# A change to a kernel

A Trainium2 kernel in raw Bass for eight cores. Each change is traced through the code before it is run; then its result is given, and at the end why.

## The inputs

From the reference program:

~~~python
kernel_name = 'mk_sandwich_d1_jaxref_1024_98165c'
def setup_inputs(seed: int = 0):
    np.random.seed(seed)
    _w = jnp.asarray
    def _L0_attn_setup():
        import jax, jax.numpy as jnp
        import numpy as np
        DIM = 1024
        STATE_DIM = 256
        SEL_HIDDEN = 512
        BATCH = 4
        SEQ = 4096
        key = jax.random.key(seed)
        ks = jax.random.split(key, 6)
        x = jax.random.normal(ks[0], (BATCH, SEQ, DIM), dtype=jnp.float32)
        W_in = jax.random.normal(ks[1], (STATE_DIM, DIM), dtype=jnp.float32) / np.sqrt(DIM)
        W_sel_in = jax.random.normal(ks[2], (SEL_HIDDEN, DIM), dtype=jnp.float32) / np.sqrt(DIM)
        W_sel_out = jax.random.normal(ks[3], (4 * STATE_DIM, SEL_HIDDEN), dtype=jnp.float32) / np.sqrt(SEL_HIDDEN)
        W_out = jax.random.normal(ks[4], (DIM, STATE_DIM), dtype=jnp.float32) / np.sqrt(STATE_DIM)
        d_param = jnp.ones((STATE_DIM,), dtype=jnp.float32)
        return {'x': x, 'W_in': W_in, 'W_sel_in': W_sel_in, 'W_sel_out': W_sel_out, 'W_out': W_out, 'd_param': d_param}
    _L0_attn_in = _L0_attn_setup()
    def _L0_ffn_setup():
        import jax, jax.numpy as jnp
        import numpy as np
        B, S, D_MODEL, D_HIDDEN = (4, 2048, 1024, 4096)
        def act_quant(x):
            scale = 127.0 / jnp.clip(jnp.max(jnp.abs(x), axis=-1, keepdims=True), 1e-05)
            return jnp.clip(jnp.round(x * scale), -128, 127) / scale
        def weight_quant(w):
            scale = 1.0 / jnp.clip(jnp.mean(jnp.abs(w)), 1e-05)
            return jnp.clip(jnp.round(w * scale), -1, 1) / scale
        def bit_linear(x, w):
            xq = x + jax.lax.stop_gradient(act_quant(x) - x)
            wq = w + jax.lax.stop_gradient(weight_quant(w) - w)
            return jnp.einsum('bsd,hd->bsh', xq, wq)
        def depthwise_conv1d(x_bcl, w, b):
            y = jax.lax.conv_general_dilated(x_bcl, w, window_strides=(1,), padding=[(1, 1)], dimension_numbers=('NCH', 'OIH', 'NCH'), feature_group_count=x_bcl.shape[1])
            return y + b[None, :, None]
        key = jax.random.key(seed)
        ks = jax.random.split(key, 5)
        lim1 = 1.0 / np.sqrt(D_MODEL)
        lim2 = 1.0 / np.sqrt(D_HIDDEN)
        limc = 1.0 / np.sqrt(3.0)
        return {'x': jax.random.normal(ks[0], (B, S, D_MODEL), dtype=jnp.float32), 'w1': jax.random.uniform(ks[1], (D_HIDDEN, D_MODEL), jnp.float32, -lim1, lim1), 'conv_w': jax.random.uniform(ks[2], (D_HIDDEN, 1, 3), jnp.float32, -limc, limc), 'conv_b': jax.random.uniform(ks[3], (D_HIDDEN,), jnp.float32, -limc, limc), 'w2': jax.random.uniform(ks[4], (D_MODEL, D_HIDDEN), jnp.float32, -lim2, lim2)}
    _L0_ffn_in = _L0_ffn_setup()
    _d = {
        "L0_attn_x": _L0_attn_in["x"],
        "L0_attn_W_in": _L0_attn_in["W_in"],
        "L0_attn_W_sel_in": _L0_attn_in["W_sel_in"],
        "L0_attn_W_sel_out": _L0_attn_in["W_sel_out"],
        "L0_attn_W_out": _L0_attn_in["W_out"],
        "L0_attn_d_param": _L0_attn_in["d_param"],
        "L0_ffn_w1": _L0_ffn_in["w1"],
        "L0_ffn_conv_w": _L0_ffn_in["conv_w"],
        "L0_ffn_conv_b": _L0_ffn_in["conv_b"],
        "L0_ffn_w2": _L0_ffn_in["w2"],
    }
    _x0 = _d["L0_attn_x"]
    _d["L0_attn_x"] = jax.random.normal(jax.random.fold_in(jax.random.key(seed), 1), (8, 4096, 1024), dtype=_x0.dtype)
    del _x0
    return _d
~~~

## The kernel

This version passes the check below. Parts that the changes do not touch are left out, as marked.

~~~python
import numpy as np
import concourse.bass as bass
import concourse.mybir as mybir
from contextlib import ExitStack
from concourse.bass_utils import run_bass_kernel_spmd
from concourse.alu_op_type import AluOpType as OP
F32 = mybir.dt.float32
BF16 = mybir.dt.bfloat16
F8 = mybir.dt.float8e4
I16 = mybir.dt.int16
AF = mybir.ActivationFunctionType
AX = mybir.AxisListType.X
D = 1024
T_TOK = 4096
# ... lines 15 to 17 left out
EPS = 1e-5
RC = 12582912.0
NG = 32
NB = 16
NF = 8
NXS = 11
# ... lines 24 to 26 left out
ORDER = ([(0, p) for p in range(32)] + [(2, p) for p in range(3)]
         + [t_ for p in range(29) for t_ in ((1, p), (2, p + 3))]
         + [(1, p) for p in range(29, 32)] + [(3, p) for p in range(32)])
NK = len(ORDER)
N_SUM = [sum(h in (0, 2) for h, _ in ORDER[:k + 1]) for k in range(NK)]
# ... lines 32 to 34 left out
    for H in range(NG + 7):
# ... lines 36 to 45 left out
PLACES = places()
def build_program():
    nc = bass.Bass("TRN2", target_bir_lowering=False)
    x_h = nc.dram_tensor("x", [T_TOK, D], F32, kind="ExternalInput").ap()
# ... lines 50 to 52 left out
    woutT_h = nc.dram_tensor("woutT", [128, 2 * D], F32, kind="ExternalInput").ap()
    w1T_h = nc.dram_tensor("w1T", [128, 8 * HD], F32, kind="ExternalInput").ap()
    w2T_h = nc.dram_tensor("w2T", [128, 32 * D], F32, kind="ExternalInput").ap()
    dp_h = nc.dram_tensor("dp", [128, 2], F32, kind="ExternalInput").ap()
# ... lines 57 to 63 stand in the diff
        at = place[0]
        place[0] = at + (cols * size[dt] + 31) // 32 * 32
        return nc.alloc_sbuf_tensor_at(name, [128, cols], dt, offset=at)
# ... lines 67 to 70 left out
    identb = sb("identb", 128, BF16)
    ones = sb("ones", 128, F32)
    dp2 = sb("dp2", 2, F32)
    cwt = sb("cwt", 96, F32)
    cbt = sb("cbt", 32, F32)
# ... lines 76 to 87 stand in the diff
    wsoT = sb("wsoT_b", 4 * D, BF16)
    woutT = sb("woutT_b", 2 * D, BF16)
    xinT = [sb("xinT%d" % k, 8 * 256, BF16) for k in range(2)]
    place[0] = both_end + 32 * 1024
# ... lines 92 to 98 stand in the diff
    ad = sb("ad", 1024, F32)
# ... lines 100 to 110 stand in the diff
    assert place[0] <= w2q_at + 32 * D
    place[0] = both_end
    h4 = sb("h4", NH4 * 512, BF16)
    xqT = [xqT0, sb("xqT1", 4096, BF16)]
# ... lines 115 to 117 left out
    acc = sb("acc", 1024, BF16)
# ... lines 119 to 131 stand in the diff
    def cols(name, n):
        if name not in sm_at:
            sm_at[name] = (sum(w for _, w in sm_at.values()), n)
        at, w = sm_at[name]
        assert w == n and at + w <= 256
        return sm[:, at:at + n]
    st_ = ExitStack()
    with st_:
        sem = lambda name: st_.enter_context(nc.semaphore(name))
        ps = lambda name, n: st_.enter_context(nc.psum_tensor(name, [128, n], F32))
        d_w = [sem("d_w%d" % k) for k in range(4)]
        d_small = [sem("d_small%d" % k) for k in range(3)]
        d_x = [sem("d_x%d" % k) for k in range(NXS)]
        d_x2 = [sem("d_x2_%d" % k) for k in range(NXS)]
# ... lines 146 to 152 stand in the diff
        v_wo = sem("v_wo")
        a_wo = sem("a_wo")
        a_abs = sem("a_abs")
# ... lines 156 to 159 left out
        v_mean = sem("v_mean")
# ... lines 161 to 167 stand in the diff
        p_u = sem("p_u")
        p_sel = sem("p_sel")
        a_u = sem("a_u")
# ... lines 171 to 177 left out
        v_ch = sem("v_ch")
# ... lines 179 to 181 left out
        v_st2 = sem("v_st2")
# ... lines 183 to 188 stand in the diff
        g_r3 = sem("g_r3")
        v_mab = sem("v_mab")
        v_inv = sem("v_inv")
        v_a1 = sem("v_a1")
        a_k = sem("a_k")
# ... lines 194 to 203 stand in the diff
        g_sv = sem("g_sv")
# ... lines 205 to 218 left out
        v_bc2 = sem("v_bc2")
# ... lines 220 to 223 left out
        v_fs = sem("v_fs")
# ... lines 225 to 231 stand in the diff
        pF = ps("pF", 2048)
        pO = ps("pO", 1024)
        pT0 = ps("pT0", 512)
        pT1 = ps("pT1", 512)
        pT0b = pT0.ap().bitcast(BF16).rearrange("p (k t) -> p k t", k=8)
        pT1b = pT1.ap().bitcast(BF16).rearrange("p (k t) -> p k t", k=8)
# ... lines 238 to 242 left out
        cw3 = cwt.ap().rearrange("p (c j) -> p c j", j=3)
# ... lines 244 to 249 stand in the diff
            gs, gk, gq = (g if g is not None and g < 4 else None for g in (gs, gk, gq))
            bu_ = in_range((H - 3) // 2, NB) if H % 2 == 1 else None
            bg = in_range((H - 4) // 2, NB) if H % 2 == 0 else None
# ... lines 253 to 268 left out
        def rows(G):
            if G == 0:
                return 1, 128, 0
            if G == NG:
                return 0, 1, T_TOK - 1
            return 0, 128, 128 * G - 1
# ... lines 275 to 278 left out
        with nc.Block() as block:
            @block.sync
            def _(sy):
# ... lines 282 to 288 stand in the diff
                    if g >= NG:
                        return
                    old = g - NXS
# ... lines 292 to 299 stand in the diff
                    while issued[0] < min(upto, NK):
                        k = issued[0]
                        h, p = ORDER[k]
                        S_, s, _ = stage(k)
# ... lines 304 to 307 left out
                        if k == 99:
                            sy.wait_ge(v_xq, 4)
                        src = w1T_h if h < 2 else w2T_h
                        sy.dma_start(out=S_[:, :], in_=src[:, D * p:D * (p + 1)]).then_inc(s, 16)
                        issued[0] += 1
                def weight_step(k):
                    if k < NK:
                        stage_weights(k + 8 if k < 88 else 100 if k < 96 else k + 4)
                load_x(0)
                load_x(1)
                stage_weights(4)
                for H in range(NG + 7):
                    load_x(H + 2)
# ... lines 321 to 371 stand in the diff
            def _(v):
                v.wait_ge(g_set, 1)
# ... lines 374 to 380 stand in the diff
                    v.wait_ge(v_wo, 2 * n + 1)
                    v.tensor_scalar(c, c, -1.0 / D, None, OP.mult).then_inc(v_wo, 1)
                def ln1_stats(g):
                    X, both = slot(g), cols("bn1_%d" % (g % 2), 12)
                    v.wait_ge(d_x[g % NXS], 16 * (g // NXS + 1))
                    if g >= 2:
                        v.wait_ge(v_st1, g - 1)
# ... lines 388 to 394 stand in the diff
                    if b >= 2:
                        v.wait_ge(p_sel, b - 1)
                    v.wait_ge(p_t1, g + 1)
                    v.tensor_copy(dst, pT0b[:, :, :]).then_inc(v_t1, 1)
                def recur(b):
# ... lines 400 to 406 left out
                    v.scalar_tensor_tensor(ad[:, 512:1024], ad[:, 512:1024], 1.0, u[:, :],
                                           OP.add, OP.mult).then_inc(v_du, 1)
                    v.wait_ge(v_du, b + 1)
                    for n in range(2):
                        init = 0.0 if b == 0 else ho[:, 256 * n + 255:256 * n + 256]
                        v.tensor_tensor_scan(
# ... lines 413 to 427 stand in the diff
                    if g:
# ... lines 429 to 431 left out
                    v.bn_stats(raw[:, 6:12], pO[:, 512:1024]).then_inc(v_raw2, 1)
                    v.wait_ge(v_raw2, g + 1)
                    v.bn_aggr(mv, raw).then_inc(v_st2, 1)
                def out_res(g):
# ... lines 436 to 449 stand in the diff
                                                for n in ("mx", "r3", "mab", "inv", "a1", "g1")]
                    v.wait_ge(g_r3, g + 1)
                    v.wait_ge(v_mx, g + 1)
                    v.tensor_scalar(mab, mx, r3, 1e-5, OP.mult, OP.max).then_inc(v_mab, 1)
                    v.wait_ge(v_mab, g + 1)
                    v.reciprocal(inv, mab).then_inc(v_inv, 1)
# ... lines 456 to 466 stand in the diff
                        i = ORDER[k][0] // 2
                        v.wait_ge(a_abs, 32 * (i + 1))
                        v.reduce_sum(wsum[:, 64 * i + 32:64 * i + 33], wsum[:, 64 * i:64 * i + 32],
                                     AX).then_inc(v_wsum, 1)
                def mean_end(i):
# ... lines 472 to 476 left out
                    if i == 0:
                        v.wait_ge(d_small[1], 16)
                        v.wait_ge(v_mean, 2)
                        v.tensor_scalar(cwt[:, :], cwt[:, :], wcons[:, 0:1], None, OP.mult).then_inc(v_mean, 1)
                for H in range(NG + 7):
# ... lines 482 to 489 stand in the diff
                        out_stats(go)
# ... lines 491 to 497 stand in the diff
                        ln3_fin(gs)
                    if ("H", H, "b") in PLACES:
                        weight_step(PLACES[("H", H, "b")])
                    if br is not None:
                        recur(br)
                    if go is not None:
                        out_res(go)
# ... lines 505 to 517 stand in the diff
                    if old >= 0:
                        v.wait_ge(p_w2, 32 * (old // 32) + 24 + (old % 32) // 4 + 1)
                    v.wait_ge(g_re, n // 4 + 1)
                    v.wait_ge(a_ev, n + 1)
                    v.tensor_scalar(h43[:, ring(n), :], hp3[:, n % 8, 0:512], cwt[:, 3 * c:3 * c + 1],
                                    cbt[:, c:c + 1], OP.mult, OP.add).then_inc(v_ts, 1)
# ... lines 524 to 589 left out
                def last_hidden():
# ... lines 591 to 617 left out
                    v.tensor_scalar(hxq[:, :], X0, -RC, None, OP.add).then_inc(v_l, 1)
                for n in range(NW + 32 + LAG + 8):
                    m = n - 32 - LAG
                    f1, s1 = n // 32, n % 32
                    gq, r = 4 + n // 8, n % 8
# ... lines 623 to 634 stand in the diff
                    if 0 <= cv < NW:
# ... lines 636 to 644 left out
                    if s1 == 2 and 1 <= f1 <= NF:
                        absmax_halves(f1 - 1)
                    if s1 == 3 and 1 <= f1 <= NF:
# ... lines 648 to 654 stand in the diff
                        last_hidden()
# ... lines 656 to 672 stand in the diff
                        a.wait_ge(v_du, b - 1)
                    a.wait_ge(p_u, b + 1)
                    a.activation(u_sb[b % 2][:, :], pT1[:, :], AF.Identity).then_inc(a_u, 1)
# ... lines 676 to 680 left out
                def bc_ev(b):
                    if b:
                        a.wait_ge(v_ch, b)
                    a.wait_ge(p_bc, b + 1)
                    a.activation(bcg[:, :], pF[:, 0:1024], AF.Tanh).then_inc(a_bc, 1)
                def ad_ev(b):
                    if b:
# ... lines 688 to 714 stand in the diff
                        h, p = ORDER[k - 1]
# ... lines 716 to 718 left out
                        a.activation(wq[:, D * p:D * (p + 1)], kw[r % 2][:, :], AF.Sign, bias=nrc,
                                     saturate=False).then_inc(a_sgn, 1)
                    if k < NK and ORDER[k][0] in (0, 2):
# ... lines 722 to 741 stand in the diff
                        u_ev(bu_)
                    if bg is not None:
# ... lines 744 to 748 left out
                    if ("H", H, "c") in PLACES:
                        weight_step(PLACES[("H", H, "c")], H)
                    if bu_ is not None:
# ... lines 752 to 757 stand in the diff
                    a.wait_ge(d_x2[k], 16 * len(range(k, NG, NXS)))
# ... lines 759 to 777 left out
                def fin_apply(G):
# ... lines 779 to 782 left out
                    a.activation(yev[G % 2][0:np_, :], pairW2[G % 2][0:np_, :], AF.Identity,
                                 bias=cols("bF%d" % (G % 2), 1)[0:np_, :],
                                 scale=cols("rF%d" % (G % 2), 1)[0:np_, :]).then_inc(a_fa, 1)
                for n in range(NW + 32 + LAG + 8):
                    m = n - 32 - LAG
                    gq, r = 4 + n // 8, n % 8
# ... lines 789 to 792 left out
                    if n < NW:
# ... lines 794 to 804 stand in the diff
# ... lines 805 to 810 left out
            def _(t):
                def ln1_T(g, H):
                    if g == 0:
                        t.wait_ge(v_set, 1)
                    else:
                        t.wait_ge(v_t1, g)
                    if 0 <= H - 10 < 4:
                        t.wait_ge(a_t2, H - 9)
                    if H in n_mean:
                        t.wait_ge(v_mean, 3 * n_mean[H] + 1)
                    t.wait_ge(a_xn, g + 1)
# ... lines 822 to 828 stand in the diff
                    i.then_inc(p_t2, 1)
                def usel_mm(b):
                    xT = xinT[b % 2]
                    if b == 0:
                        t.wait_ge(d_w[0], 16)
                    else:
                        t.wait_ge(a_u, b)
                    t.wait_ge(v_t1, 2 * b + 2)
# ... lines 837 to 890 left out
                for H in range(NG + 7):
                    gT, go, gs, gk, gq, bu_, bg, br = steps(H)
                    if go is not None:
                        out_mm(go)
                    if gT is not None:
# ... lines 896 to 902 stand in the diff
                        usel_mm(bu_)
                    if bg is not None:
                        gates_mm(bg)
# ... lines 906 to 921 stand in the diff
                    f, c = n // 32, n % 32
                    xT = xqT[f % 2].ap().rearrange("p (g k t) -> p g k t", g=4, k=8)
                    if c == 0:
                        t.wait_ge(a_t2, 4 * f + 4)
                    if n >= 2:
                        t.wait_ge(a_ev, n - 1)
                    for k in range(8):
                        i = t.matmul(bankW1[n % 2], w1q[:, HD * k + 128 * c:HD * k + 128 * (c + 1)],
                                     xT[:, :, k, :], start=(k == 0), stop=(k == 7))
                    i.then_inc(p_w1, 1)
                def w2_mm(m):
                    f, g, j = m // 32, (m % 32) // 8, m % 8
                    G = m // 8
# ... lines 935 to 947 left out
                for n in range(NW + 32 + LAG + 8):
                    m = n - 32 - LAG
                    f1, s1 = n // 32, n % 32
                    gq, r = 4 + n // 8, n % 8
                    if n < NW:
                        w1_mm(n)
                    if s1 == 3 and 1 <= f1 <= NF:
# ... lines 955 to 958 left out
                        for g in range(4):
                            i = t.transpose(pT0b[:, g, :], amax[:, 128 * g:128 * (g + 1)], identb[:, :])
                        i.then_inc(p_am, 1)
                    if s1 == 4 and 1 <= f1 <= NF:
                        f = f1 - 1
                        s2 = cols("sc2_%d" % (f % 2), 4)
                        t.wait_ge(v_sc, f + 1)
                        t.wait_ge(a_t2, min(4 * f + 8, NG))
                        for g in range(4):
                            i = t.matmul(pT1[:, 128 * g:128 * (g + 1)], s2[:, g:g + 1].to_broadcast([128, 128]),
                                         identf[:, :], start=True, stop=True)
# ... lines 970 to 972 left out
                    if m == NW:
# ... lines 974 to 976 left out
                        for c in range(32):
                            for jj in range(2):
                                i = t.matmul(pb[0:1, 512 * jj:512 * (jj + 1)], hxq[:, c:c + 1],
                                             w2q[:, D * c + 512 * jj:D * c + 512 * (jj + 1)],
                                             start=(c == 0), stop=(c == 31))
                        i.then_inc(p_w2, 1)
                    if gq < NG and r == 5:
# ... lines 984 to 990 stand in the diff
                        t.matmul(pT0[0:1, 0:128], cols("mxx", 1), identf[:, :], start=True,
                                 stop=True).then_inc(p_l, 1)
                        t.wait_ge(v_bc2, NF - 1)
# ... lines 994 to 997 left out
            def _(g):
                g.memset(consts[:, 0:1], RC)
# ... lines 1000 to 1030 stand in the diff
                    g.tensor_scalar(e2, mv[:, 1:2], EPS, None, OP.add).then_inc(g_e2, 1)
                    g.wait_ge(g_e2, i + 1)
                    g.tensor_tensor(r2, e2, nhalf, OP.pow).then_inc(g_r2, 1)
# ... lines 1034 to 1039 left out
                def weight_step(k):
# ... lines 1041 to 1043 left out
                    S_, s, landed = stage(k)
# ... lines 1045 to 1053 left out
                    g.tensor_scalar(kw[r % 2][:, :], S_[:, :], wcons[:, h:h + 1], rcc,
                                    OP.mult, OP.add).then_inc(g_rnd, 1)
                for H in range(NG + 7):
                    gT, go, gs, gk, gq, bu_, bg, br = steps(H)
                    if H < NG:
# ... lines 1059 to 1066 stand in the diff
                        ln3_chain(gs)
                    for pos in "bcd":
                        if ("H", H, pos) in PLACES:
# ... lines 1070 to 1087 left out
                def fin_chain(G):
                    np_ = 1 if G == NG else 128
# ... lines 1090 to 1118 stand in the diff
                    if n < NW and n % 4 == 0:
# ... lines 1120 to 1122 left out
                    if ("n", n) in PLACES:
                        weight_step(PLACES[("n", n)])
                    if n < NW and n % 4 == 3:
# ... lines 1126 to 1135 stand in the diff
    def fm(w, nchunk):
# ... lines 1137 to 1170 left out
~~~

## The check

Each version is built for the chip and then run in the instruction-level simulator with its race detector on. The run must end, and the outputs must be finite and agree with the reference within bounds. A version can fail by a data race, a semaphore race, a deadlock, NaN or inf, wrong values, a read of memory that it has not written, or a refusal by the build. The simulator fills memory that was never written with NaN and refuses most reads of bytes that still belong to an earlier tile. The race detector takes semaphore waits and drains, with what follows from them, as order. Queue order serves between TensorE's matmuls and transposes, except in the row-tile case below; on another engine it does not order a compute instruction's write after an earlier compute instruction's read, whatever the distance. It also counts as data races, when nothing orders them, two engines on one PSUM bank and 32-partition quadrant, reads included; two matmuls from different row tiles of one tiling mode into one bank and quadrant; and two Pool instructions in which different Q7 cores both read or both write the same 16 partitions, the cores being counted from each operand's start partition. A wait on an engine's compute instruction covers its earlier compute instructions. Most reads of SBUF or PSUM bytes last written under another tensor's name are refused, padding included.

## Change 1, to the kernel above

~~~diff
--- before.py
+++ after.py
@@ -57,7 +57,6 @@
     cw_h = nc.dram_tensor("cw", [128, 96], F32, kind="ExternalInput").ap()
     cb_h = nc.dram_tensor("cb", [128, 32], F32, kind="ExternalInput").ap()
     out_h = nc.dram_tensor("out", [T_TOK, D], F32, kind="ExternalOutput").ap()
-    x2_h = nc.dram_tensor("x2c", [T_TOK, D], F32, kind="Internal").ap()
     place = [(nc.sbuf_base + 31) // 32 * 32]
     size = {F32: 4, BF16: 2, F8: 1}
     def sb(name, cols, dt):
@@ -76,12 +75,11 @@
     wcons = sb("wcons", 4, F32)
     consts = sb("consts", 8, F32)
     wsum = sb("wsum", 128, F32)
-    nmean = sb("nmean", NG + 2, F32)
-    meanS = sb("meanS", NG + 1, F32)
+    mv1 = sb("mv1", 2 * NG, F32)
     sm = sb("sm", 256, F32)
     xqT0 = sb("xqT0", 4096, BF16)
-    shift = sb("shift", 128, F32)
-    wrap = sb("wrap", 128, F32)
+    x2q = [sb("x2q%d" % k, D, F32) for k in range(2)]
+    xqm = sb("xqm", D, BF16)
     both_end = place[0]
     winT = sb("winT_b", 8 * NST, BF16)
     wselT = sb("wselT_b", 8 * SEL, BF16)
@@ -92,7 +90,7 @@
     kw = [sb("kw%d" % k, D, F32) for k in range(2)]
     stgC = [sb("stgC%d" % k, D, F32) for k in range(4)]
     assert place[0] <= both_end + NH4 * 1024
-    xs = [sb("xs%d" % k, D + 2, F32) for k in range(NXS)]
+    xs = [sb("xs%d" % k, D, F32) for k in range(NXS)]
     xn = [sb("xn%d" % k, D, BF16) for k in range(2)]
     selh = sb("selh", 4 * 256, BF16)
     u_sb = [sb("u_sb%d" % k, 512, BF16) for k in range(2)]
@@ -100,11 +98,7 @@
     bcg = sb("bcg", 1024, BF16)
     bu = sb("bu", 512, F32)
     hsc = [sb("hsc%d" % k, 512, F32) for k in range(2)]
-    ch = sb("ch", 512, F32)
     ysb = [sb("ysb%d" % k, 512, BF16) for k in range(2)]
-    kqA = stgC[3]
-    xqmA = sb("xqmA", D, BF16)
-    junk = sb("junk", D, BF16)
     a_end = place[0]
     place[0] = w2q_at
     stg = [sb("stg%d" % k, D, F32) for k in range(8)]
@@ -119,13 +113,9 @@
     mag = sb("mag", 1024, BF16)
     amax = sb("amax", 512, BF16)
     bc2 = [sb("bc2_%d" % k, 512, BF16) for k in range(2)]
-    x2q = [sb("x2q%d" % k, D, F32) for k in range(2)]
-    xqmB = sb("xqmB", D, BF16)
-    junkB = sb("junkB", D, BF16)
     hx = sb("hx", 64, F32)
     hxq = sb("hxq", 32, BF16)
     yev = [sb("yev%d" % k, D, F32) for k in range(2)]
-    x2r = [sb("x2r%d" % k, D, F32) for k in range(2)]
     b_end = place[0]
     assert max(a_end, b_end) <= nc.sbuf_usable_end, (a_end, b_end, nc.sbuf_usable_end)
     sm_at = {}
@@ -146,7 +136,6 @@
         d_stg = [sem("d_stg%d" % k) for k in range(8)]
         d_stgC = [sem("d_stgC%d" % k) for k in range(4)]
         d_xq = [sem("d_xq%d" % k) for k in range(2)]
-        d_xr = [sem("d_xr%d" % k) for k in range(2)]
         d_out = [sem("d_out%d" % k) for k in range(2)]
         g_set = sem("g_set")
         v_set = sem("v_set")
@@ -161,7 +150,8 @@
         v_raw1 = sem("v_raw1")
         v_st1 = sem("v_st1")
         g_e1 = sem("g_e1")
-        g_c = sem("g_c")
+        g_r1 = sem("g_r1")
+        g_b1 = sem("g_b1")
         a_xn = sem("a_xn")
         p_t1 = sem("p_t1")
         v_t1 = sem("v_t1")
@@ -183,6 +173,7 @@
         g_e2 = sem("g_e2")
         g_r2 = sem("g_r2")
         v_x2 = sem("v_x2")
+        v_cen = sem("v_cen")
         v_mx = sem("v_mx")
         a_sq = sem("a_sq")
         g_e3 = sem("g_e3")
@@ -194,10 +185,7 @@
         v_xq = sem("v_xq")
         p_t2 = sem("p_t2")
         a_t2 = sem("a_t2")
-        p_mS = sem("p_mS")
-        v_mS = sem("v_mS")
         g_z = sem("g_z")
-        v_z = sem("v_z")
         p_w1 = sem("p_w1")
         a_ev = sem("a_ev")
         g_re = sem("g_re")
@@ -225,7 +213,6 @@
         g_f = sem("g_f")
         g_fc = sem("g_fc")
         a_fa = sem("a_fa")
-        g_fo = sem("g_fo")
         v_l = sem("v_l")
         a_l = sem("a_l")
         p_l = sem("p_l")
@@ -244,6 +231,8 @@
         rcc, nhalf, nrc = consts[:, 0:1], consts[:, 1:2], consts[:, 3:4]
         one1 = ones[:, 0:1]
         slot = lambda g: xs[g % NXS]
+        xb = lambda g: x2q[g % 2 if g >= 4 else 0]
+        sq_out = lambda g: xqm if g >= 4 else x2q[1]
         in_range = lambda g, n: g if 0 <= g < n else None
         def steps(H):
             gT, go, gs, gk, gq = (in_range(H - d, NG) for d in (1, 6, 7, 8, 9))
@@ -282,7 +271,7 @@
                 sy.dma_start(out=dp2[:, :], in_=dp_h[:, :]).then_inc(d_small[0], 16)
                 sy.dma_start(out=cwt[:, :], in_=cw_h[:, :]).then_inc(d_small[1], 16)
                 sy.dma_start(out=cbt[:, :], in_=cb_h[:, :]).then_inc(d_small[2], 16)
-                sy.dma_start(out=kqA[:, :], in_=woutT_h[:, 0:D]).then_inc(d_w[3], 16)
+                sy.dma_start(out=kw[1][:, :], in_=woutT_h[:, 0:D]).then_inc(d_w[3], 16)
                 sy.wait_ge(d_w[3], 16)
                 sy.dma_start(out=kw[0][:, :], in_=woutT_h[:, D:2 * D]).then_inc(d_w[3], 16)
                 def load_x(g):
@@ -292,8 +281,8 @@
                     if old >= 0:
                         sy.wait_ge(d_x2[old % NXS], 16 * (old // NXS + 1))
                         if old < 4:
-                            sy.wait_ge(a_k, old + 1)
-                    sy.dma_start(out=slot(g)[:, 0:D], in_=x_h[128 * g:128 * (g + 1), :]).then_inc(
+                            sy.wait_ge(v_cen, old + 1)
+                    sy.dma_start(out=slot(g)[:, :], in_=x_h[128 * g:128 * (g + 1), :]).then_inc(
                         d_x[g % NXS], 16)
                 issued = [0]
                 def stage_weights(upto):
@@ -321,51 +310,29 @@
                     g = in_range(H - 7, NG)
                     if g is not None:
                         sy.wait_ge(v_x2, g + 1)
-                        sy.dma_start(out=x2_h[128 * g:128 * (g + 1), :], in_=slot(g)[:, 0:D]).then_inc(
+                        sy.dma_start(out=out_h[128 * g:128 * (g + 1), :], in_=slot(g)[:, :]).then_inc(
                             d_x2[g % NXS], 16)
                     for pos in "abcd":
                         if ("H", H, pos) in PLACES:
                             weight_step(PLACES[("H", H, pos)])
                 sy.wait_ge(v_x2, NG)
-                sy.wait_ge(a_t2, 4)
                 for k in range(NXS):
                     sy.wait_ge(d_x2[k], 16 * len(range(k, NG, NXS)))
                 def load_x2q(g):
                     if g < NG:
                         if g >= 6:
                             sy.wait_ge(v_xq, g - 1)
-                        sy.dma_start(out=x2q[g % 2][:, :], in_=x2_h[128 * g:128 * (g + 1), :]).then_inc(
+                        sy.dma_start(out=x2q[g % 2][:, :], in_=out_h[128 * g:128 * (g + 1), :]).then_inc(
                             d_xq[g % 2], 16)
-                def load_x2(G):
-                    if G > NG:
-                        return
-                    p0, p1, r0 = rows(G)
-                    if G >= 2:
-                        sy.wait_ge(g_fo, G - 1)
-                    else:
-                        sy.wait_ge(v_z, 1)
-                    sy.dma_start(out=x2r[G % 2][p0:p1, 0:D], in_=x2_h[r0:r0 + p1 - p0, :]).then_inc(
-                        d_xr[G % 2], 16)
-                def store(G):
-                    p0, p1, r0 = rows(G)
-                    sy.wait_ge(g_fo, G + 1)
-                    sy.dma_start(out=out_h[r0:r0 + p1 - p0, :], in_=yev[G % 2][p0:p1, :]).then_inc(
-                        d_out[G % 2], 16)
                 load_x2q(4)
                 load_x2q(5)
                 for n in range(NW + 32 + LAG + 8):
                     m = n - 32 - LAG
-                    if n % 8 == 3 and 4 + n // 8 < NG:
-                        load_x2q(4 + n // 8 + 2)
+                    gq, r = 4 + n // 8, n % 8
+                    if gq < NG and r == 5:
+                        load_x2q(gq + 2)
                     if ("n", n) in PLACES:
                         weight_step(PLACES[("n", n)])
-                    if n == 32:
-                        load_x2(0)
-                        load_x2(1)
-                    if m >= 11 and m % 8 == 3 and (m - 11) // 8 < NG:
-                        store((m - 11) // 8)
-                        load_x2((m - 11) // 8 + 2)
-                store(NG)
                 for k in range(2):
                     sy.wait_ge(d_out[k], 16 * len(range(k, NG + 1, 2)))
             @block.vector
@@ -374,7 +341,7 @@
                 v.tensor_copy(identb[:, :], identf[:, :]).then_inc(v_set, 1)
                 v.wait_ge(d_small[0], 16)
                 v.tensor_scalar_mul(dp2[:, :], dp2[:, :], 0.5).then_inc(v_set, 1)
-                for n, w in enumerate((kqA, kw[0])):
+                for n, w in enumerate((kw[1], kw[0])):
                     c = cols("wom%d" % n, 1)
                     v.wait_ge(d_w[3], 16 * (n + 1))
                     v.reduce_sum(c, w[:, :], AX).then_inc(v_wo, 1)
@@ -388,7 +355,7 @@
                     v.bn_stats(both[:, 0:6], X[:, 0:512])
                     v.bn_stats(both[:, 6:12], X[:, 512:1024]).then_inc(v_raw1, 1)
                     v.wait_ge(v_raw1, g + 1)
-                    v.bn_aggr(X[:, D:D + 2], both).then_inc(v_st1, 1)
+                    v.bn_aggr(mv1[:, 2 * g:2 * g + 2], both).then_inc(v_st1, 1)
                 def ln1_Tev(g):
                     b, s = g // 2, g % 2
                     dst = xinT[b % 2].ap().rearrange("p (k t) -> p k t", k=8)[:, :, 128 * s:128 * (s + 1)]
@@ -413,15 +380,15 @@
                             h[:, 256 * n:256 * (n + 1)], ad[:, 256 * n:256 * (n + 1)],
                             bu[:, 256 * n:256 * (n + 1)], init, OP.mult, OP.add).then_inc(v_scan, 1)
                     v.wait_ge(v_scan, 2 * b + 2)
-                    v.tensor_tensor(ch[:, :], bcg[:, 512:1024], h[:, :], OP.mult).then_inc(v_ch, 1)
+                    v.tensor_tensor(bu[:, :], bcg[:, 512:1024], h[:, :], OP.mult).then_inc(v_ch, 1)
                     if b == 0:
                         v.wait_ge(v_set, 2)
                     if b >= 2:
                         v.wait_ge(p_o, 2 * b - 2)
                     v.wait_ge(v_ch, b + 1)
-                    v.scalar_tensor_tensor(y[:, 0:256], ad[:, 512:768], dp2[:, 0:1], ch[:, 0:256],
+                    v.scalar_tensor_tensor(y[:, 0:256], ad[:, 512:768], dp2[:, 0:1], bu[:, 0:256],
                                            OP.mult, OP.add)
-                    v.scalar_tensor_tensor(y[:, 256:512], ad[:, 768:1024], dp2[:, 1:2], ch[:, 256:512],
+                    v.scalar_tensor_tensor(y[:, 256:512], ad[:, 768:1024], dp2[:, 1:2], bu[:, 256:512],
                                            OP.mult, OP.add).then_inc(v_y, 1)
                 def out_stats(g):
                     raw, mv = cols("bn2", 12), cols("m2_%d" % (g % 2), 2)
@@ -436,14 +403,21 @@
                     X = slot(g)
                     v.wait_ge(g_r2, g + 1)
                     v.wait_ge(a_xn, g + 1)
-                    v.scalar_tensor_tensor(X[:, 0:D], pO[:, :], cols("r2_%d" % (g % 2), 1), X[:, 0:D],
+                    v.scalar_tensor_tensor(X[:, :], pO[:, :], cols("r2_%d" % (g % 2), 1), X[:, :],
                                            OP.mult, OP.add).then_inc(v_x2, 1)
-                def ln3_max(g, src):
+                def ln3_center(g):
+                    X = xb(g)
                     if g < 4:
                         v.wait_ge(v_x2, g + 1)
+                        if g:
+                            v.wait_ge(v_xq, g)
                     else:
                         v.wait_ge(d_xq[g % 2], 16 * (g // 2 - 1))
-                    v.tensor_reduce(cols("mx%d" % (g % 2), 1), src[:, 0:D], AX, OP.max,
+                    v.tensor_scalar(X[:, :], (slot(g) if g < 4 else X)[:, :], mv1[:, 2 * g:2 * g + 1], None,
+                                    OP.subtract).then_inc(v_cen, 1)
+                def ln3_max(g):
+                    v.wait_ge(v_cen, g + 1)
+                    v.tensor_reduce(cols("mx%d" % (g % 2), 1), xb(g)[:, :], AX, OP.max,
                                     apply_absolute_value=True).then_inc(v_mx, 1)
                 def ln3_fin(g):
                     mx, r3, mab, inv, a1, g1 = [cols("%s%d" % (n, g % 2), 1)
@@ -456,11 +430,11 @@
                     v.tensor_scalar(g1, mab, 1.0 / 127.0, None, OP.mult)
                     v.wait_ge(v_inv, g + 1)
                     v.tensor_scalar(a1, r3, inv, 127.0, OP.mult, OP.mult).then_inc(v_a1, 1)
-                def quant_x(g, kq, xqm):
+                def quant_x(g):
                     if g:
                         v.wait_ge(p_t2, g)
                     v.wait_ge(a_k, g + 1)
-                    v.tensor_scalar(xqm[:, :], kq[:, :], -RC, cols("g1%d" % (g % 2), 1),
+                    v.tensor_scalar(xqm[:, :], xb(g)[:, :], -RC, cols("g1%d" % (g % 2), 1),
                                     OP.add, OP.mult).then_inc(v_xq, 1)
                 def weight_step(k):
                     if k < NK and ORDER[k] in ((0, 31), (2, 31)):
@@ -482,8 +456,6 @@
                     gT, go, gs, gk, gq, bu_, bg, br = steps(H)
                     if H in n_mean:
                         mean_end(n_mean[H])
-                    if gs is not None:
-                        ln3_max(gs, slot(gs))
                     if H < NG:
                         ln1_stats(H)
                     if go is not None:
@@ -491,7 +463,10 @@
                     if gT is not None:
                         ln1_Tev(gT)
                     if gk is not None:
-                        quant_x(gk, kqA, xqmA)
+                        quant_x(gk)
+                    if gs is not None:
+                        ln3_center(gs)
+                        ln3_max(gs)
                     if ("H", H, "a") in PLACES:
                         weight_step(PLACES[("H", H, "a")])
                     if gs is not None:
@@ -505,13 +480,9 @@
                     for pos in "cd":
                         if ("H", H, pos) in PLACES:
                             weight_step(PLACES[("H", H, pos)])
-                    if H == NG + 2:
-                        v.wait_ge(p_mS, 1)
-                        v.tensor_scalar(meanS[:, :], pT1[:, 0:NG + 1], -1.0, None, OP.mult).then_inc(v_mS, 1)
                 for k in range(NXS):
                     v.wait_ge(d_x2[k], 16 * len(range(k, NG, NXS)))
                 v.wait_ge(p_o, NG)
-                v.wait_ge(a_t2, 4)
                 v.wait_ge(d_small[2], 16)
                 def conv0(n):
                     c, old = n % 32, n - NH4
@@ -623,12 +594,14 @@
                     if s1 == 4 and 1 <= f1 <= NF:
                         bcast(f1 - 1)
                     if gq < NG:
+                        if r == 0:
+                            ln3_center(gq)
                         if r == 1:
-                            ln3_max(gq, x2q[gq % 2])
+                            ln3_max(gq)
                         if r == 3:
                             ln3_fin(gq)
                         if r == 4:
-                            quant_x(gq, x2q[gq % 2], xqmB)
+                            quant_x(gq)
                     cv, mx = n - 1, n - 3
                     if m % 2 == 0 and 0 <= m // 2 + 1 < NW // 2:
                         quant_mul(m // 2 + 1)
@@ -648,7 +621,6 @@
                         scales(f1 - 1)
                     if n == 31:
                         v.wait_ge(a_sgn, 64)
-                        v.memset(x2r[0][0:1, :], 0.0).then_inc(v_z, 1)
                     if m >= 8 and m % 8 == 0 and m // 8 - 1 < NG:
                         fin_stats(m // 8 - 1)
                     if n == NW + 2:
@@ -656,17 +628,17 @@
                 fin_stats(NG)
             @block.scalar
             def _(a):
-                for n, w in enumerate((kqA, kw[0])):
+                for n, w in enumerate((kw[1], kw[0])):
                     a.wait_ge(v_wo, 2 * n + 2)
                     a.activation(woutT[:, D * n:D * (n + 1)], w[:, :], AF.Identity,
                                  bias=cols("wom%d" % n, 1)).then_inc(a_wo, 1)
-                a.wait_ge(g_set, 2)
+                a.wait_ge(g_set, 1)
                 a.wait_ge(a_wo, 2)
                 def ln1_xn(g):
                     if g >= 2:
                         a.wait_ge(p_t1, g - 1)
-                    a.wait_ge(g_c, g + 1)
-                    a.activation(xn[g % 2][:, :], slot(g)[:, 0:D], AF.Identity,
+                    a.wait_ge(g_b1, g + 1)
+                    a.activation(xn[g % 2][:, :], slot(g)[:, :], AF.Identity, bias=cols("b1_%d" % (g % 2), 1),
                                  scale=cols("r1_%d" % (g % 2), 1)).then_inc(a_xn, 1)
                 def u_ev(b):
                     if b >= 2:
@@ -688,27 +660,25 @@
                         a.wait_ge(v_y, b)
                     a.wait_ge(p_ad, b + 1)
                     a.activation(ad[:, :], pF[:, 1024:2048], AF.Tanh, scale=0.5).then_inc(a_ad, 1)
-                def ln3_sq(g, src, jk):
-                    if g < 4:
-                        a.wait_ge(v_x2, g + 1)
+                def ln3_sq(g):
+                    a.wait_ge(v_cen, g + 1)
+                    if g >= 4:
+                        a.wait_ge(p_t2, g)
                     else:
-                        a.wait_ge(d_xq[g % 2], 16 * (g // 2 - 1))
-                    a.wait_ge(a_abs, N_SUM[PLACES[("H", g + 7, "a")] - 1] if g < 4 else N_SUM[NK - 1])
-                    if g:
-                        a.wait_ge(a_sq, g)
-                    a.activation(jk[:, :], src[:, 0:D], AF.Square,
+                        if g:
+                            a.wait_ge(a_sq, g)
+                    a.activation(sq_out(g)[:, :], xb(g)[:, :], AF.Square,
                                  accum_out=cols("ssq%d" % (g % 2), 1)).then_inc(a_sq, 1)
-                def quant_k(g, src, kq):
-                    if 0 < g < 4:
-                        a.wait_ge(v_xq, g)
+                def quant_k(g):
                     a.wait_ge(v_a1, g + 1)
-                    a.activation(kq[:, :], src[:, 0:D], AF.Identity, bias=rcc,
+                    a.activation(xb(g)[:, :], xb(g)[:, :], AF.Identity, bias=rcc,
                                  scale=cols("a1%d" % (g % 2), 1)).then_inc(a_k, 1)
-                def quant_Tev(g, dst, bank):
+                def quant_Tev(g, bank):
                     if g >= 8:
                         a.wait_ge(p_w1, 32 * (g // 4 - 1))
                     a.wait_ge(p_t2, g + 1)
-                    a.activation(dst.rearrange("p (k t) -> p k t", k=8), bank[:, :, :],
+                    i = D * (g % 4)
+                    a.activation(xqT[g // 4 % 2][:, i:i + D].rearrange("p (k t) -> p k t", k=8), bank[:, :, :],
                                  AF.Identity).then_inc(a_t2, 1)
                 def weight_step(k, H=None):
                     if k and ORDER[k - 1][0] in (1, 3):
@@ -722,20 +692,14 @@
                         h, p = ORDER[k]
                         S_, s, landed = stage(k)
                         a.wait_ge(s, landed)
-                        if N_SUM[k] > 1:
-                            a.wait_ge(a_abs, N_SUM[k] - 1)
-                        if H in (7, 8, 9, 10):
-                            a.wait_ge(a_sq, H - 6)
-                        a.activation(junk[:, :], S_[:, :], AF.Abs,
+                        a.activation(S_[:, :], S_[:, :], AF.Abs,
                                      accum_out=wsum[:, 32 * h + p:32 * h + p + 1]).then_inc(a_abs, 1)
                 for H in range(NG + 7):
                     gT, go, gs, gk, gq, bu_, bg, br = steps(H)
                     if gs is not None:
-                        ln3_sq(gs, slot(gs), junk)
+                        ln3_sq(gs)
                     if gq is not None:
-                        quant_Tev(gq, xqT0[:, D * gq:D * (gq + 1)], pT0b)
-                    if gk is not None:
-                        quant_k(gk, slot(gk), kqA)
+                        quant_Tev(gq, pT0b)
                     if ("H", H, "a") in PLACES:
                         weight_step(PLACES[("H", H, "a")], H)
                     if bu_ is not None:
@@ -752,6 +716,8 @@
                         selh_ev(bu_)
                     if bg is not None:
                         ad_ev(bg)
+                    if gs is not None:
+                        quant_k(gs)
                     if ("H", H, "d") in PLACES:
                         weight_step(PLACES[("H", H, "d")], H)
                 for k in range(NXS):
@@ -794,11 +760,11 @@
                         evac(n)
                     if gq < NG:
                         if r == 1:
-                            ln3_sq(gq, x2q[gq % 2], junkB)
+                            ln3_sq(gq)
                         if r == 3:
-                            quant_k(gq, x2q[gq % 2], x2q[gq % 2])
+                            quant_k(gq)
                         if r == 6:
-                            quant_Tev(gq, xqT[gq // 4 % 2][:, D * (gq % 4):D * (gq % 4 + 1)], pT1b)
+                            quant_Tev(gq, pT1b)
                     if ("n", n) in PLACES:
                         weight_step(PLACES[("n", n)])
                     if m >= 10 and m % 8 == 2 and (m - 10) // 8 < NG:
@@ -822,7 +788,7 @@
                     for k in range(8):
                         i = t.transpose(pT0b[:, k, :], xn[g % 2][:, 128 * k:128 * (k + 1)], identb[:, :])
                     i.then_inc(p_t1, 1)
-                def quant_T(g, xqm, bank):
+                def quant_T(g, bank):
                     t.wait_ge(v_xq, g + 1)
                     for c in range(8):
                         i = t.transpose(bank[:, c, :], xqm[:, 128 * c:128 * (c + 1)], identb[:, :])
@@ -896,7 +862,7 @@
                         ln1_T(gT, H)
                     if gq is not None:
                         t.wait_ge(v_t1, gT + 1)
-                        quant_T(gq, xqmA, pT0b)
+                        quant_T(gq, pT0b)
                     if ("H", H, "a") in PLACES:
                         weight_step(PLACES[("H", H, "a")], H)
                     if bu_ is not None:
@@ -906,16 +872,8 @@
                     for pos in "bcd":
                         if ("H", H, pos) in PLACES:
                             weight_step(PLACES[("H", H, pos)], H)
-                    if H == NG + 2:
-                        t.wait_ge(g_set, 3)
-                        t.wait_ge(g_c, NG)
-                        t.wait_ge(a_u, NB)
-                        t.matmul(pT1[:, 0:NG + 1], shift[:, :], nmean[:, 1:NG + 2], start=True, stop=False)
-                        t.matmul(pT1[:, 0:NG + 1], wrap[:, :], nmean[:, 0:NG + 1], start=False,
-                                 stop=True).then_inc(p_mS, 1)
                 t.wait_ge(v_x2, NG)
                 t.wait_ge(a_ad, NB)
-                t.wait_ge(v_mS, 1)
                 t.wait_ge(a_t2, 4)
                 t.wait_ge(a_sgn, 32)
                 def w1_mm(n):
@@ -984,7 +942,7 @@
                         t.wait_ge(a_t2, gq)
                         if f1:
                             t.wait_ge(v_bc2, f1)
-                        quant_T(gq, xqmB, pT1b)
+                        quant_T(gq, pT1b)
                     if n == NW + 2:
                         t.wait_ge(v_sc, NF - 1)
                         t.wait_ge(v_l, 4)
@@ -1000,31 +958,23 @@
                 g.memset(consts[:, 1:2], -0.5)
                 g.memset(consts[:, 3:4], -RC)
                 g.memset(ones[:, :], 1.0).then_inc(g_z, 1)
-                g.memset(nmean[:, 0:1], 0.0)
-                g.memset(nmean[:, NG + 1:NG + 2], 0.0)
                 g.wait_ge(g_z, 1)
                 g.affine_select(identf[:, :], ones[:, :], [[1, 128]], OP.is_equal, 0.0,
                                 base=0, channel_multiplier=-1).then_inc(g_set, 1)
-                g.wait_ge(g_set, 1)
-                g.affine_select(shift[:, :], ones[:, :], [[1, 128]], OP.is_equal, 0.0,
-                                base=-1, channel_multiplier=-1).then_inc(g_set, 1)
-                g.affine_select(wrap[:, :], ones[:, :], [[1, 128]], OP.is_equal, 0.0,
-                                base=127, channel_multiplier=-1).then_inc(g_set, 1)
                 g.dma_start(out=winT[:, :], in_=winT_h[:, :]).then_inc(d_w[0], 16)
                 g.dma_start(out=wselT[:, :], in_=wselT_h[:, :]).then_inc(d_w[1], 16)
                 g.dma_start(out=wsoT[:, :], in_=wsoT_h[:, :]).then_inc(d_w[2], 16)
                 def ln1_chain(i):
-                    X, r1, e1 = slot(i), cols("r1_%d" % (i % 2), 1), cols("e1_%d" % (i % 2), 1)
+                    m1, v1 = mv1[:, 2 * i:2 * i + 1], mv1[:, 2 * i + 1:2 * i + 2]
+                    e1, r1, b1 = [cols("%s_%d" % (n, i % 2), 1) for n in ("e1", "r1", "b1")]
                     g.wait_ge(v_st1, i + 1)
-                    g.tensor_scalar(e1, X[:, D + 1:D + 2], EPS, None, OP.add).then_inc(g_e1, 1)
-                    g.tensor_scalar(nmean[:, i + 1:i + 2], X[:, D:D + 1], -1.0, None, OP.mult).then_inc(g_e1, 1)
-                    g.wait_ge(g_e1, 2 * i + 1)
-                    g.tensor_tensor(r1, e1, nhalf, OP.pow)
-                def ln1_center(i):
-                    X = slot(i)
-                    g.wait_ge(g_e1, 2 * i + 2)
-                    g.tensor_scalar(X[:, 0:D], X[:, 0:D], nmean[:, i + 1:i + 2], one1, OP.add,
-                                    OP.mult).then_inc(g_c, 1)
+                    if i >= 2:
+                        g.wait_ge(a_xn, i - 1)
+                    g.tensor_scalar(e1, v1, EPS, None, OP.add).then_inc(g_e1, 1)
+                    g.wait_ge(g_e1, i + 1)
+                    g.tensor_tensor(r1, e1, nhalf, OP.pow).then_inc(g_r1, 1)
+                    g.wait_ge(g_r1, i + 1)
+                    g.tensor_scalar(b1, m1, r1, -1.0, OP.mult, OP.mult).then_inc(g_b1, 1)
                 def out_chain(i):
                     mv, r2, e2 = cols("m2_%d" % (i % 2), 2), cols("r2_%d" % (i % 2), 1), cols("e2_%d" % (i % 2), 1)
                     g.wait_ge(v_st2, i + 1)
@@ -1059,8 +1009,6 @@
                         ln1_chain(H)
                     if go is not None:
                         out_chain(go)
-                    if H < NG:
-                        ln1_center(H)
                     if ("H", H, "a") in PLACES:
                         weight_step(PLACES[("H", H, "a")])
                     if gs is not None:
@@ -1090,29 +1038,25 @@
                     g2 = cols("g2x", 1)[0:1, :] if G == NG else cols("g2_%d" % (G // 4 % 2), 4)[:, G % 4:G % 4 + 1]
                     mF, vF = cols("mF", 2)[0:np_, 0:1], cols("mF", 2)[0:np_, 1:2]
                     eF, rs, rF, bF = [cols("%s%d" % (n, G % 2), 1)[0:np_, :] for n in ("eF", "rsF", "rF", "bF")]
-                    m1 = meanS[0:np_, G:G + 1]
                     if G >= 2:
                         g.wait_ge(a_fa, G - 1)
                     g.wait_ge(v_fs, G + 1)
                     if G == NG:
                         g.wait_ge(v_l, 8)
                     g.tensor_scalar(eF, vF, g2, g2, OP.mult, OP.mult).then_inc(g_f, 1)
-                    g.wait_ge(g_f, 5 * G + 1)
+                    g.wait_ge(g_f, 4 * G + 1)
                     g.tensor_scalar(eF, eF, EPS, None, OP.add).then_inc(g_f, 1)
-                    g.wait_ge(g_f, 5 * G + 2)
+                    g.wait_ge(g_f, 4 * G + 2)
                     g.tensor_tensor(rs, eF, nhalf[0:np_, :], OP.pow).then_inc(g_f, 1)
-                    g.wait_ge(g_f, 5 * G + 3)
+                    g.wait_ge(g_f, 4 * G + 3)
                     g.tensor_scalar(rF, rs, g2, None, OP.mult).then_inc(g_f, 1)
-                    g.wait_ge(g_f, 5 * G + 4)
-                    g.tensor_scalar(bF, mF, rF, m1, OP.mult, OP.subtract).then_inc(g_f, 1)
-                    g.wait_ge(g_f, 5 * G + 5)
-                    g.tensor_scalar(bF, bF, -1.0, None, OP.mult).then_inc(g_fc, 1)
-                def fin_add(G):
-                    np_ = 1 if G == NG else 128
-                    Y, X2 = yev[G % 2], x2r[G % 2]
-                    g.wait_ge(d_xr[G % 2], 16 * (G // 2 + 1))
+                    g.wait_ge(g_f, 4 * G + 4)
+                    g.tensor_scalar(bF, mF, rF, -1.0, OP.mult, OP.mult).then_inc(g_fc, 1)
+                def add_out(G):
+                    p0, p1, r0 = rows(G)
                     g.wait_ge(a_fa, G + 1)
-                    g.tensor_tensor(Y[0:np_, :], Y[0:np_, :], X2[0:np_, 0:D], OP.add).then_inc(g_fo, 1)
+                    g.dma_start(out=out_h[r0:r0 + p1 - p0, :], in_=yev[G % 2][p0:p1, :],
+                                accum_op=OP.add).then_inc(d_out[G % 2], 16)
                 for n in range(NW + 32 + LAG + 8):
                     m = n - 32 - LAG
                     gq, r = 4 + n // 8, n % 8
@@ -1126,10 +1070,10 @@
                         save(n // 4)
                     if m >= 8 and m % 8 == 0 and m // 8 - 1 < NG:
                         fin_chain(m // 8 - 1)
-                    if m >= 10 and m % 8 == 2 and (m - 10) // 8 < NG:
-                        fin_add((m - 10) // 8)
+                    if m >= 11 and m % 8 == 3 and (m - 11) // 8 < NG:
+                        add_out((m - 11) // 8)
                 fin_chain(NG)
-                fin_add(NG)
+                add_out(NG)
     return nc
 def _host_layout(inputs):
     f32 = np.float32
~~~

### Trace

**Step 1. Hunks.**
- DRAM `x2c` goes; x2 is stored in `out_h` and read back from there.
- `nmean`, `meanS`, `shift`, `wrap`, `ch`, `xqmA`, `junk`, `xqmB`, `junkB`, `x2r` go. `mv1`, persistent `x2q` and `xqm` arrive. `xs` loses two columns.
- Semaphores: `g_r1`, `g_b1`, `v_cen` added; `g_c`, `d_xr`, `p_mS`, `v_mS`, `v_z`, `g_fo` removed.
- The first half of woutT is staged in `kw[1]`.
- LN1 keeps x uncentred; `ln1_xn` takes bias b1. `ln3_center` is new on VectorE.
- `recur` writes the C*h product into `bu`.
- Abs runs in place on `S_`; Square writes `x2q[1]` (g<4) or `xqm`.
- `quant_k` is in place and moves to `gs`, late in H.
- TensorE loses the mean-shift matmuls.
- `fin_chain` has four `g_f` steps per G; `add_out` is an accumulating Pool DMA.

**Step 2. Arithmetic.** Was the mean restored elsewhere? Before, x2 was centred and `meanS` entered bF. Now x2 = x + r2*pO, with mean that of x, because woutT has its row mean subtracted (`bias=cols("wom%d" % n, 1)`). `ln3_center` subtracts `mv1[:, 2g]`, and bF = -mF*rF. `ln1_xn` gives r1*x - m1*r1. The sums agree.

**Step 3. LN1 chain.** `g_e1` and `g_r1` each rise once per i; the waits are i+1. For i=2 the wait `a_xn` 1 frees e1, r1 and b1 of i=0. ScalarE waits `g_b1` i+1, after r1 through `g_r1`. `mv1` has its own columns per g. `ln3_center` reads them after `v_x2` g+1, and `out_res` waited `a_xn`, hence `g_b1`, hence `v_st1`. Ordered.

**Step 4. Does `load_x` overwrite a slot still needed?** At H=9, g=11, old=0: sync waits the d_x2 store and `v_cen` 1. The centring at VectorE H=7 is the last reader. At old>=4 the store is last. Closed by `sy.wait_ge(v_cen, old + 1)`.

**Step 5. x2q in phase A.** g=0: centre writes x2q[0]; max and Square read it; `quant_k` waits `v_a1` 1, which follows `v_mx` and `g_r3` (and so a_sq). `quant_x` waits `a_k` 1. g=1: centre waits `v_xq` 1. Square's x2q[1] output is serialised by `a_sq` g. ssq of g-2 was consumed before `v_a1`, which ScalarE already waited.

**Step 6. Does ScalarE waiting on VectorE at the head of H deadlock?** H=9: ScalarE `ln3_sq(2)` needs centre(2), which needs `quant_x(1)`. That needs `a_k` 2 (ScalarE H=8) and `p_t2` 1. TensorE `quant_T(0)` at H=9 needs `a_xn` 9 (ScalarE H=8), `v_t1` 9 (VectorE, before `quant_x`) and `v_xq` 1 (H=8). No need for ScalarE at H=9. At H=10 `ln1_T` waits `a_t2` 1, from ScalarE H=9. `quant_k(gs)` needs `ln3_fin`, which precedes `recur` on VectorE, and Pool's `ln3_chain`, fed by `a_sq`. No cycle in the printed lines.

**Step 7. `bu` reuse.** The product is written after `v_scan` 2b+2, so the scans have read bu. Can the next batch overwrite bu while y(b) reads it? The write stands in left-out lines. Between `recur(b)` and `recur(b+1)` VectorE runs `out_stats(2b)` at H=2b+6, reading pO after `out_mm(2b)`, which consumes y(b). `ad_ev` also waits `v_y`. The same-engine hazard is covered by the pO dependency.

**Step 8. Abs in place.** Halves 0 and 2 of ORDER only sum; halves 1 and 3 reload for rounding. The in-place result thus has no reader that needs signs. Each tile has its own `wsum` column, so the removed junk serialisation protected nothing left.

**Step 9. `kw[1]` early use.** Its readers finish by `a_wo` 2. Pool's first rounding needs `wcons`, derived from abs sums that ScalarE issues after `a_wo`, so the dependency chain covers it.

**Step 10. Phase change.** Sync no longer waits `a_t2` 4 before `load_x2q(4)`. Is x2q still in use? `v_x2` NG comes from VectorE at H=37, after `quant_x(3)` at H=11, which waited `a_k` 4; a wait on a compute instruction covers its engine's earlier compute instructions. All d_x2 are waited before out_h is read. TensorE's dropped `v_mS`: pT1's last reader is `u_ev(15)`, before `ad_ev(15)`, and `a_ad` NB is waited.

**Step 11. Phase B.** gq=4: centre at r=0 waits d_xq 16; Square at r=1 waits `p_t2` 4 before scribbling on xqm; `quant_x` at r=4 follows `a_k`; `quant_T` at r=5. gq=6: sync at gq=4, r=5 waits `v_xq` 5, so x2q[0] is free, and d_xq reaches 32 = 16*(3-1). gq=31: load 33 is skipped.

**Step 12. Accumulate into out_h.** The Trainium skill's DMA page warns that an accumulate loses writes that land between its read and write, and allows it only from GpSimd. `add_out(0)` covers rows 0..126, G=1 rows 127..254, G=32 row 4095: disjoint. Earlier stores are complete through the d_x2 waits. Readers x2q(G) and x2q(G-1) precede through d_xq, quantisation, W1, W2 and `a_fa`. Each tile adds once. yev reuse needs a d_out wait in left-out `fin_apply` lines, which the old store also needed; d_out still counts 16 per G.

**Step 13. fin_chain.** Waits 4G+1..4G+4 match four increments; bF increments `g_fc` once. G=32 ends at 132.

**Step 14. Space.** Taking w1q and w2q as fp8 (64 KiB) and identf as 512 B in left-out lines, the persistent part is 65536+22112 = 87648. Phase A adds 57344 for weights, xinT, kw and stgC, then 67584 (xs 45056, xn 4096, selh 2048, u_sb 2048, ad 4096, bcg 2048, bu 2048, hsc 4096, ysb 2048): 212576 plus the base. The SBUF page's 208 KiB is 212992, leaving 416 bytes less the base. The change adds 2656 here; phase B shrinks by 11328. The base is not printed; a small one fits. This stays the open risk.

**Step 15. Weighing.** No printed line leaves a race or cycle. The riskiest new access is the accumulate into out_h, closed by `g.wait_ge(a_fa, G + 1)` with its chain back to d_xq and d_x2. The residual doubt is the tight phase A total. The forecast is a pass.

Verdict before the run: it passes the check (chance of passing: 80 in 100).

### Result

The version passed the check. It also gave the right result on a Trainium2 chip.

## Why change 1 passed

A near version deadlocked:

~~~text
DeadlockException: Deadlock detected!
simulate(): machine quiescent with 5 timeline(s) still parked — deadlock:
  Core 0: ACT is stuck at I-5339 (EventSemaphore, just before kernel.py:693): g_set (Sem145) is 1 and must be >= 2. Everything found on this core that adds to it has run; PL I-15382 (TensorScalarAffineSelect, kernel.py:939) is the last in program order.
  Core 0: PE is stuck at I-8683 (EventSemaphore, just before kernel.py:781): a_xn (Sem160) is 0 and must be >= 1. ACT I-5344 (Activation, kernel.py:649) would add 1, but comes 5 instructions after I-5339, where ACT is stuck; 31 more instructions would add to it.
[cut]
~~~

From that version to this one (the hunks that bear on the fault; 21 others are left out):

~~~diff
--- before.py
+++ after.py
@@ -641,5 +633,5 @@
                     a.activation(woutT[:, D * n:D * (n + 1)], w[:, :], AF.Identity,
                                  bias=cols("wom%d" % n, 1)).then_inc(a_wo, 1)
-                a.wait_ge(g_set, 2)
+                a.wait_ge(g_set, 1)
                 a.wait_ge(a_wo, 2)
                 def ln1_xn(g):
~~~

The change deletes two of the three Pool instructions that raise `g_set`: the `affine_select` into `shift` and the one into `wrap`. Only the one into `identf` still ends in `.then_inc(g_set, 1)`, so the count stops at 1. The place that breaks most easily is ScalarE's start-up wait. This version lowers it to `a.wait_ge(g_set, 1)`, and TensorE's `t.wait_ge(g_set, 3)` goes with the mean matmuls.

The near version differs there by `a.wait_ge(g_set, 2)`. Its message says exactly this: ACT is stuck, "g_set (Sem145) is 1 and must be >= 2", everything that adds to it has run, and the last adder is the `TensorScalarAffineSelect`. PE then starves on `a_xn`, which ACT would raise five instructions later. In the kernel before the change the same wait was met because `g_set` reached 3.

The lower wait still covers the constants: the memsets of `consts` precede the `identf` select on Pool, and the check counts a wait on a compute instruction as covering that engine's earlier compute instructions. The deciding rule comes from the code and the message: a wait cannot pass a value larger than all remaining increments. The 21 other hunks that differ are not printed, and the printed part of the message does not point to them.

The trace in hindsight. The decisive point went untraced: steps 1 and 6 never count `g_set`, whose increments fall from three to one while ScalarE's wait falls from 2 to 1. Step 6's search for a cycle covers only the LN3 and transpose hand-offs. The totals recount: 212576 bytes, 416 below 208 KiB, growth 2656, and 132 for the final `g_f`. Step 14's "a small one fits" was a guess about the base; the build accepting the kernel settles it. Step 7 rested on the left-out write of `bu` and placing of `recur`, step 12 on the left-out `d_out` wait, and step 6 partly on left-out ScalarE and Pool lines; the check found no race or deadlock there. The chip run gave the right result.

To carry over. When a change deletes instructions that increment a semaphore, recount its remaining increments and compare the total with every wait on it, start-up waits on other engines included; then check that a lowered wait still covers the earlier writes it stood for.
